# A change to a kernel

A Trainium2 kernel in raw Bass. Each change is traced through the code before it is run; then its result is given, and at the end why.

## The inputs

From the reference program:

~~~python
kernel_name = 'mk_xattn_seq_d2_seqx_r8_3dee25'
~~~

The reference program's inputs, by name, type and shape:

~~~text
x: float32 [2, 512, 128]
ctx_1024: float32 [2, 77, 128]
L0_xattn_ln1_g: float32 [128]
L0_xattn_ln1_b: float32 [128]
L0_xattn_ln2_g: float32 [128]
L0_xattn_ln2_b: float32 [128]
L0_xattn_ln3_g: float32 [128]
L0_xattn_ln3_b: float32 [128]
L0_xattn_a1_wq: float32 [128, 128]
L0_xattn_a1_wk: float32 [128, 128]
L0_xattn_a1_wv: float32 [128, 128]
L0_xattn_a1_wo: float32 [128, 128]
L0_xattn_a1_bo: float32 [128]
L0_xattn_a2_wq: float32 [128, 128]
L0_xattn_a2_wk: float32 [128, 128]
L0_xattn_a2_wv: float32 [128, 128]
L0_xattn_a2_wo: float32 [128, 128]
L0_xattn_a2_bo: float32 [128]
L0_xattn_ff_w1: float32 [128, 1024]
L0_xattn_ff_b1: float32 [1024]
L0_xattn_ff_w2: float32 [512, 128]
L0_xattn_ff_b2: float32 [128]
L0_xattn_d_q1: float32 [1]
L0_xattn_d_k1: float32 [1]
L0_xattn_d_v1: float32 [1]
L0_xattn_d_w1: float32 [1]
L0_xattn_d_q2: float32 [1]
L0_xattn_d_k2: float32 [1]
L0_xattn_d_v2: float32 [1]
L0_xattn_d_w2: float32 [1]
L1_xattn_W_qkv: float32 [128, 384]
L1_xattn_W_self_out: float32 [128, 128]
L1_xattn_W_q: float32 [128, 128]
L1_xattn_W_kv: float32 [128, 256]
L1_xattn_W_cross_out: float32 [128, 128]
L1_xattn_W1: float32 [128, 512]
L1_xattn_b1: float32 [512]
L1_xattn_W2: float32 [512, 128]
L1_xattn_b2: float32 [128]
L1_xattn_ln1_scale: float32 [128]
L1_xattn_ln1_bias: float32 [128]
L1_xattn_ln2_scale: float32 [128]
L1_xattn_ln2_bias: float32 [128]
L1_xattn_ln3_scale: float32 [128]
L1_xattn_ln3_bias: float32 [128]
~~~

## The kernel

This version passes the check below. Parts that the changes do not touch are left out, as marked.

~~~python
import struct
from contextlib import ExitStack
import concourse.bass as bass
from concourse import mybir
F32 = mybir.dt.float32
BF16 = mybir.dt.bfloat16
FP16 = mybir.dt.float16
ALU = mybir.AluOpType
ACT = mybir.ActivationFunctionType
AX = mybir.AxisListType
P = 128
B, N, M = 2, 512, 77
H, DH = 16, 8
NB = N // P
F1 = 1024
F2 = 512
NC = F2 // P
VE = DH + 1
SCALE = float(DH) ** -0.5
EPS0, EPS1 = 1e-5, 1e-6
RND = 1.5 * 2.0 ** 23
H16 = 1024.0
BIG = 1.0e30
PARTS = 3
NSH = PARTS
ROWS = 96
assert NSH + PARTS * PARTS * DH <= ROWS
ONES2 = struct.unpack("<f", struct.pack("<HH", 0x3F80, 0x3F80))[0]
HW = 5 * N // 2
KOFF = [0, N, 2 * N, N + 384]
AHEAD = 6
GH = 4
LN_NAMES = ["L0_xattn_ln1_g", "L0_xattn_ln1_b", "L0_xattn_ln2_g", "L0_xattn_ln2_b", "L0_xattn_ln3_g", "L0_xattn_ln3_b",
            "L1_xattn_ln1_scale", "L1_xattn_ln1_bias", "L1_xattn_ln2_scale", "L1_xattn_ln2_bias",
            "L1_xattn_ln3_scale", "L1_xattn_ln3_bias"]
VROWS = len(LN_NAMES) + F1 // P + F2 // P
COL_B1_0 = len(LN_NAMES)
COL_B1_1 = COL_B1_0 + F1 // P
SCALARS = ["L0_xattn_d_q1", "L0_xattn_d_k1", "L0_xattn_d_v1", "L0_xattn_d_w1",
           "L0_xattn_d_q2", "L0_xattn_d_k2", "L0_xattn_d_v2", "L0_xattn_d_w2"]
SQUARE = ["L0_xattn_a1_wq", "L0_xattn_a1_wk", "L0_xattn_a1_wv", "L0_xattn_a1_wo",
          "L0_xattn_a2_wq", "L0_xattn_a2_wk", "L0_xattn_a2_wv", "L0_xattn_a2_wo",
          "L1_xattn_W_self_out", "L1_xattn_W_q", "L1_xattn_W_cross_out"]
BIASES = ["L0_xattn_a1_bo", "L0_xattn_a2_bo", "L0_xattn_ff_b2", "L1_xattn_b2"]
def build(nc, ins, out):
    ctx = ExitStack()
    with ctx:
        def sb(name, shape, dt=F32):
            return ctx.enter_context(nc.sbuf_tensor(name, shape, dt))
        def sem(name):
            return ctx.enter_context(nc.semaphore(name))
        x = sb("x", [P, B * NB, P])
        xhat = sb("xhat", [P, B * NB, P])
        nT = sb("nT", [P, B * N])
        stats = sb("stats", [P, B * NB, 6])
        mv = sb("mv", [P, B * NB, 2])
        vareps = sb("vareps", [P, B * NB])
        rstd = sb("rstd", [P, B * NB])
        neghalf = sb("neghalf", [P, NB])
        ident = sb("ident", [P, P])
        ident16 = sb("ident16", [P, P], FP16)
        identb = sb("identb", [P, P], BF16)
        mask_qk = sb("mask_qk", [P, P], BF16)
        mask_kq = sb("mask_kq", [P, P], BF16)
        headmask = sb("headmask", [P, H])
        ones_row = sb("ones_row", [1, P])
        scal_row = sb("scal_row", [1, 8])
        scal = sb("scal", [P, 8])
        rscal = sb("rscal", [P, 8])
        lgs = sb("lgs", [P, 2])
        ods = sb("ods", [P, 2])
        vrows = sb("vrows", [VROWS, P])
        cols = sb("cols", [P, VROWS])
        wsq = {n: sb("w_" + n, [P, P]) for n in SQUARE}
        wqkv = sb("wqkv", [P, 3 * P])
        wkv = sb("wkv", [P, 2 * P])
        bias_bc = {n: sb("bc_" + n, [P, P]) for n in BIASES}
        ffw1 = sb("ffw1", [P, F1])
        ffw2 = sb("ffw2", [P, NC, P])
        w1 = sb("w1", [P, F2])
        w2 = sb("w2", [P, NC, P])
        ctx_tok = sb("ctx_tok", [M, B, P])
        ctxT = sb("ctxT", [P, B * M])
        qt = sb("qt", [P, N])
        qt2 = sb("qt2", [P, N])
        wqk = qt2[:, 0:2 * P]
        qi = sb("qi", [P, B * N], BF16)
        ki = sb("ki", [P, B * N], BF16)
        vi = sb("vi", [P, B * NB * P], BF16)
        q_st = sb("q_st", [ROWS, B * H * N], BF16)
        k_st = sb("k_st", [P, B * H * N], BF16)
        arena = sb("arena", [P, 2 * GH * HW])
        pexp = arena[:, 0:4 * N].rearrange("p (j q n) -> p j q n", j=2, q=2)
        psums = sb("psums", [P, 2, 2])
        rsum = sb("rsum", [P, 2, 2])
        prec = sb("prec", [P, 2, 2])
        nmax = sb("nmax", [P, 2, 2])
        nbias = sb("nbias", [P, 2, 2])
        share = sb("share", [P, 6 * N])
        p16 = share[:, 0:4 * N].bitcast(FP16).rearrange("p (r j q n) -> p r j q n", r=2, j=2, q=2)
        pT = share[:, 4 * N:6 * N].bitcast(BF16).rearrange("p (j q k n) -> p j q k n", j=2, q=2, k=NB)
        otok = sb("otok", [P, B, N])
        oT = xhat[:].rearrange("p n d -> p (n d)")
        k2T = sb("k2T", [P, B * M], BF16)
        k2bd = sb("k2bd", [P, B, H, M], BF16)
        v2i = sb("v2i", [M, B, P], BF16)
        kT1 = sb("kT1", [P, B * M])
        k1bd = sb("k1bd", [P, B, H, M])
        v1x = sb("v1x", [M, B * H * VE + 32])
        xs, xp0, xp1, xn0, xn1 = (arena[:, k * H * M:(k + 1) * H * M].rearrange("p (h m) -> p h m", h=H)
                                  for k in range(5))
        xpr, xnr = (xp0, xp1), (xn0, xn1)
        x16 = sb("x16", [P, H, M], FP16)
        xmax = sb("xmax", [P, H])
        xsum = sb("xsum", [P, H])
        xtmp = sb("xtmp", [P, H])
        xrec = sb("xrec", [P, 2, H])
        xpT1 = sb("xpT1", [M, H * P])
        xpT = xpT1[:, 0:H * P // 2].bitcast(BF16)
        grec = sb("grec", [P, 4 * GH])
        qp, kp = ([t[:, (3 * w) * N // 2:(3 * w + 3) * N // 2].bitcast(BF16).rearrange("p (t n) -> p t n", t=PARTS)
# ... lines 122 to 132 left out
        ps = ctx.enter_context(nc.psum_tensor("ps", [P, 8, N], F32))
        scr_q = nc.dram_tensor("scr_q", [B, PARTS, P, N], BF16, kind="Internal").ap()
        scr_k = nc.dram_tensor("scr_k", [B, 2 * PARTS - 1, P, N], BF16, kind="Internal").ap()
        scr_m = nc.dram_tensor("scr_m", [B, PARTS * H, N], BF16, kind="Internal").ap()
# ... lines 137 to 154 left out
        ctx_Ts = sem("ctx_Ts")
        x_scores, x_max, x_sub, x_exp, x_chain, x_norm, x_16, x_T, x_evac, x_pv = (sem("x_" + n) for n in
            ["scores", "max", "sub", "exp", "chain", "norm", "16", "T", "evac", "pv"])
        y_scores, y_max, y_sub, y_exp, y_T, y_evac, y_pv, y_ox, y_oT, y_rec, y_norm = (sem("y_" + n) for n in
# ... lines 159 to 171 left out
        def tok(b):
            return slice(NB * b, NB * b + NB)
        def feat(b):
            return slice(N * b, N * b + N)
        def glue_banks(stage, b):
            if stage == 1:
                return 6 + b, 6 + b
            if stage == 4 and b == 1:
                return 7, 7
            return 4 * b, 4 * b + 1
        def after_attention(g):
            return [1, 2, 4, 5][g // B]
        def bank16(k):
            return ps[:, k, :].bitcast(FP16)
        @block.sync
        def _(sp):
            xv = ins["x"].rearrange("b (n p) d -> p (b n) d", p=P)
            def row(n, r):
                return sp.dma_start(vrows[r:r + 1, :], ins[n].rearrange("(a n) -> a n", a=1))
# ... lines 191 to 194 left out
            for n in ["L0_xattn_a1_wq", "L0_xattn_a1_wk", "L0_xattn_a1_wv"]:
                sp.dma_start(wsq[n][:], ins[n]).then_inc(ld["w_a1"], 16)
            sp.dma_start(ctx_tok[:], ins["ctx_1024"].rearrange("b m d -> m b d")).then_inc(ld["ctx"], 16)
            for n in ["L0_xattn_a2_wk", "L0_xattn_a2_wv"]:
                sp.dma_start(wsq[n][:], ins[n]).then_inc(ld["w_ctx"], 16)
            sp.dma_start(wkv[:], ins["L1_xattn_W_kv"]).then_inc(ld["w_ctx"], 16)
            for r in range(2, len(LN_NAMES)):
# ... lines 202 to 206 left out
            for n in BIASES:
                sp.dma_start(bias_bc[n][:], ins[n].partition_broadcast(P)).then_inc(ld["bias"], 16)
            for n in ["L0_xattn_a1_wo", "L0_xattn_a2_wo"]:
                sp.dma_start(wsq[n][:], ins[n]).then_inc(ld["wo"], 16)
            sp.dma_start(wsq["L0_xattn_a2_wq"][:], ins["L0_xattn_a2_wq"]).then_inc(ld["w_a2"], 16)
            sp.dma_start(ffw1[:], ins["L0_xattn_ff_w1"]).then_inc(ld["ff"], 16)
            sp.dma_start(ffw2[:], ins["L0_xattn_ff_w2"].rearrange("(c p) n -> p c n", p=P)).then_inc(ld["ff"], 16)
            sp.dma_start(wqkv[:], ins["L1_xattn_W_qkv"]).then_inc(ld["l1a"], 16)
            for n in ["L1_xattn_W_self_out", "L1_xattn_W_q", "L1_xattn_W_cross_out"]:
                sp.dma_start(wsq[n][:], ins[n]).then_inc(ld["l1a"], 16)
            sp.dma_start(w1[:], ins["L1_xattn_W1"]).then_inc(ld["l1b"], 16)
            sp.dma_start(w2[:], ins["L1_xattn_W2"].rearrange("(c p) n -> p c n", p=P)).then_inc(ld["l1b"], 16)
# ... lines 219 to 263 left out
            def rstd_of(g):
                b = g % B
                pool.wait_ge(ln_var, g + 1)
                pool.tensor_tensor(rstd[:, tok(b)], vareps[:, tok(b)], neghalf[:], ALU.pow).then_inc(ln_rstd, 1)
# ... lines 268 to 294 left out
            def block_diagonal(src, dst):
                for b in range(B):
                    pool.tensor_tensor(dst[:, b], src[:, b * M:(b + 1) * M].unsqueeze(1).to_broadcast([P, H, M]),
                                       headmask[:].unsqueeze(2).to_broadcast([P, H, M]), ALU.mult).then_inc(c_bd, 1)
# ... lines 299 to 304 left out
            def quantise_heads(first, last):
                with pool.Fori(first, last) as k:
                    for r in range(2):
                        for j in range(2):
                            quantise(2 * k + r, r, j)
# ... lines 310 to 312 left out
            def normalise(v, r):
                pool.wait_ge(x_chain, 3 * v + 3)
                if not (isinstance(v, int) and v < 2):
                    pool.wait_ge(x_16, v - 1)
                pool.nop(nofuse=True)
                pool.tensor_tensor(xnr[r], xpr[r], xrec[:, r, :].unsqueeze(2).to_broadcast([P, H, M]), ALU.mult)\
                    .then_inc(x_norm, 1)
# ... lines 320 to 335 left out
            block_diagonal(kT1, k1bd)
            rstd_of(8)
            rstd_of(9)
            rstd_of(10)
            rstd_of(11)
        @block.scalar
        def _(act):
            for k, n in enumerate(SCALARS):
                act.dma_start(scal_row[0:1, k:k + 1], ins[n].rearrange("(a n) -> a n", a=1)).then_inc(ld["scal"], 16)
            def norm_out(g):
                s, b = g // B, g % B
                act.wait_ge(ln_T, g + 1)
                if g == 0:
                    act.wait_ge(consts_dve, 1)
                nc.scalar.activation(nT[:, feat(b)], ps[:, glue_banks(s, b)[0], :], ACT.Identity,
                                     bias=cols[:, 2 * s + 1:2 * s + 2], scale=cols[:, 2 * s:2 * s + 1])\
                    .then_inc(ln_out, 1)
            def out_T(g):
                b = g % B
                bank = glue_banks(after_attention(g), b)[0]
                act.wait_ge(o_T, g + 1)
                nc.scalar.activation(oT[:, feat(b)], ps[:, bank, :], ACT.Copy).then_inc(o_Ts, 1)
            def integers(n, dst, rows=P, width=N):
                act.wait_ge(qclip, n)
                nc.scalar.activation(dst, qt2[0:rows, 0:width], ACT.Copy, bias=-RND).then_inc(q_int, 1)
            act.wait_ge(k_ident, 4)
            nc.scalar.activation(ident16[:], ident[:], ACT.Copy).then_inc(k_ids, 1)
            nc.scalar.activation(identb[:], ident[:], ACT.Copy).then_inc(k_ids, 1)
            norm_out(0)
            integers(1, qi[:, feat(0)])
            norm_out(1)
            integers(2, ki[:, feat(0)])
            integers(3, vi[:, feat(0)])
            act.wait_ge(k_head, 3)
            act.wait_ge(q_int, 2)
            def mask_k0(first, last):
                for h in range(first, last):
                    nc.scalar.activation(k_st[:, h * N:(h + 1) * N], ki[:, feat(0)], ACT.Copy,
                                         scale=headmask[:, h:h + 1]).then_inc(a_mask, 1)
            mask_k0(0, 1)
            integers(4, qi[:, feat(1)])
            act.wait_ge(ctx_T, 1)
            nc.scalar.activation(ctxT[:], ps[:, 4, 0:B * M], ACT.Copy).then_inc(ctx_Ts, 1)
            mask_k0(1, 2)
            integers(5, ki[:, feat(1)])
            mask_k0(2, 3)
            integers(6, vi[:, feat(1)])
            act.wait_ge(cols_all, 1)
            nc.scalar.activation(cols[:, 2:VROWS], ps[:, 0, 162:160 + VROWS], ACT.Copy).then_inc(c_kv1, 1)
            nc.scalar.activation(kT1[:], ps[:, 0, 0:B * M], ACT.Copy).then_inc(c_kv1, 1)
            act.wait_ge(k_rest, 6)
            nc.scalar.activation(v1x[:, 0:B * H * VE].rearrange("m (r e) -> m r e", e=VE)[:, :, 0:DH],
                                 ps[0:M, 0, 256:512].rearrange("m (r e) -> m r e", e=DH), ACT.Copy).then_inc(c_kv1, 1)
            integers(7, k2T[:], width=B * M)
            integers(8, v2i[:].rearrange("m b n -> m (b n)"), rows=M, width=B * P)
            mask_k0(3, H // 2)
            def exps(i, j):
                u = 2 * i + j
                act.wait_ge(a_max, u + 1)
                nc.scalar.activation(nbias[:, j, :], nmax[:, j, :], ACT.Copy, scale=lgs[:, 0:1]).then_inc(a_bias, 1)
                act.wait_ge(a_bias, u + 1)
                if not (isinstance(i, int) and i == 0):
                    act.wait_ge(a_quant, u - 1)
                for q in range(2):
                    nc.scalar.activation(pexp[:, j, q, :], ps[:, 2 * j + q, :], ACT.Exp,
                                         bias=nbias[:, j, q:q + 1], scale=lgs[:, 0:1],
                                         accum_out=psums[:, j, q:q + 1]).then_inc(a_exp, 1)
            for j in range(2):
                exps(0, j)
            def exp_scores(first, last):
                with act.Fori(first, last) as i:
                    for j in range(2):
                        exps(i, j)
            exp_scores(1, 20)
            out_T(0)
            exp_scores(20, 26)
            norm_out(2)
            exp_scores(26, 28)
            integers(9, qi[:, feat(0)])
            exp_scores(28, B * H)
            def cross_exp(v, r):
                act.wait_ge(x_sub, v + 1)
                if not (isinstance(v, int) and v < 2):
                    act.wait_ge(x_norm, v - 1)
                nc.scalar.activation(xpr[r], xs, ACT.Exp, scale=lgs[:, 1:2]).then_inc(x_exp, 1)
            def cross_16(v, r):
                act.wait_ge(x_norm, v + 1)
                if not (isinstance(v, int) and v == 0):
                    act.wait_ge(x_T, v)
                nc.scalar.activation(x16[:], xnr[r], ACT.Copy, bias=H16).then_inc(x_16, 1)
            cross_exp(0, 0)
            out_T(1)
            cross_exp(1, 1)
            cross_16(0, 0)
            cross_exp(2, 0)
            cross_16(1, 1)
            norm_out(3)
            cross_exp(3, 1)
            integers(10, qi[:, feat(1)])
            cross_16(2, 0)
            with act.Fori(2, NB) as k:
                cross_exp(2 * k, 0)
                cross_16(2 * k - 1, 1)
                cross_exp(2 * k + 1, 1)
                cross_16(2 * k, 0)
            out_T(2)
            cross_16(B * NB - 1, 1)
            norm_out(4)
            out_T(3)
            for b in range(B):
                for c in range(NC):
                    n = NC * b + c
                    act.wait_ge(f_mm, n + 1)
                    if n >= 2:
                        act.wait_ge(f_mul, n - 1)
                    nc.scalar.activation(gact[:, c % 2, :], ps[:, 4 * b + 2 * (c % 2), :], ACT.Gelu,
                                         bias=cols[:, COL_B1_0 + NC + c:COL_B1_0 + NC + c + 1]).then_inc(f_act, 1)
                if b == 0:
                    norm_out(5)
            for b in range(B):
                norm_out(6 + b)
                for w, dst in enumerate([qp[b], kp[b]]):
                    act.wait_ge(proj_done, 8 + 3 * b + w + 1)
                    nc.scalar.activation(dst[:, 0, :], ps[:, 4 * b + 1 + w, :], ACT.Copy).then_inc(s_hi, 1)
                for w, dst in enumerate([qp[b], kp[b]]):
                    act.wait_ge(s_r, 2 * b + w + 1)
                    nc.scalar.activation(dst[:, 1, :], res[:, w, :], ACT.Copy).then_inc(s_mid, 1)
            def shift_rows(b):
                act.wait_ge(m_T, b + 1)
                if b == 1:
                    act.wait_ge(m_scr, 16)
                nc.scalar.activation(nmT[:], ps[0:PARTS * H, 0, :].bitcast(BF16)[:, 0:N], ACT.Copy).then_inc(m_Ts, 1)
            def exp_T(i, g, group, r):
                if g == 0 and not (isinstance(group, int) and group < 2):
                    act.wait_ge(p_pv, group - 1)
                act.wait_ge(p_scores, 3 * i + 1)
                nc.scalar.activation(pt1[:, r, g, 0:N], ps[:, 2, :], ACT.Exp, scale=SCALE).then_inc(p_exp, 1)
                act.wait_ge(p_scores, 3 * i + 2)
                nc.scalar.activation(pt1[:, r, g, N:2 * N], ps[:, 3, :], ACT.Exp, scale=SCALE).then_inc(p_exp, 1)
                act.wait_ge(p_scores, 3 * i + 3)
                nc.scalar.activation(pt1[:, r, g, 2 * N:HW], ps[:, 4, 0:N // 2], ACT.Exp, scale=SCALE)\
                    .then_inc(p_exp, 1)
            def copy_out(group, r):
                act.wait_ge(p_pv, group + 1)
                if not (isinstance(group, int) and group == 0):
                    act.wait_ge(p_T, group)
                nc.scalar.activation(ox[:], ps[:, 5 + r, :], ACT.Copy).then_inc(p_ox, 1)
            def exp_heads(group, r, first=0, last=GH):
                for g in range(first, last):
                    exp_T(GH * group + g, g, group, r)
                    if g == 2 and not (isinstance(group, int) and group == 0):
                        copy_out(group - 1, 1 - r)
            def copy_q(b):
                act.wait_ge(proj_done, 14 + b + 1)
                nc.scalar.activation(gact[:, b, :], ps[:, glue_banks(4, b)[1], :], ACT.Copy).then_inc(y_q, 1)
            shift_rows(0)
            exp_heads(0, 0)
            exp_heads(1, 1)
            exp_heads(2, 0)
            exp_heads(3, 1, last=1)
            shift_rows(1)
            exp_heads(3, 1, first=1)
            exp_heads(4, 0)
            exp_heads(5, 1, last=2)
            out_T(4)
            exp_heads(5, 1, first=2)
            exp_heads(6, 0, last=3)
            norm_out(8)
            exp_heads(6, 0, first=3)
            exp_heads(7, 1, last=1)
            copy_q(0)
            exp_heads(7, 1, first=1)
            copy_out(2 * GH - 1, 1)
            out_T(5)
            def cross1_exp(v, r):
                act.wait_ge(y_sub, v + 1)
                if not (isinstance(v, int) and v < 2):
                    act.wait_ge(y_T, 4 * v - 4)
                nc.scalar.activation(xpr[r], xs, ACT.Exp, scale=SCALE).then_inc(y_exp, 1)
            def cross1_copy(v):
                if not (isinstance(v, int) and v == 0):
                    act.wait_ge(y_pv, v)
                for k in range(4):
                    act.wait_ge(y_T, 4 * v + k + 1)
                    nc.scalar.activation(xpT1[:, GH * k * P:GH * (k + 1) * P], ps[0:M, 4 + k % 2, :], ACT.Copy)\
                        .then_inc(y_evac, 1)
            def cross1_ox(v):
                act.wait_ge(y_pv, v + 1)
                if not (isinstance(v, int) and v == 0):
                    act.wait_ge(y_oT, v)
                nc.scalar.activation(ox[:], ps[:, 6, :], ACT.Copy).then_inc(y_ox, 1)
# ... lines 527 to 537 left out
            with act.Fori(2, NB) as k:
                for r in range(2):
                    cross1_copy(2 * k + r - 1)
                    cross1_ox(2 * k + r - 2)
                    cross1_exp(2 * k + r, r)
            out_T(6)
            cross1_copy(B * NB - 1)
            cross1_ox(B * NB - 2)
            norm_out(10)
            cross1_ox(B * NB - 1)
            def relu(b):
                for c in range(NC):
                    act.wait_ge(g_mm, NC * b + c + 1)
                    nc.scalar.activation(gg[:, c, feat(b)], ps[:, 4 * b + c, :], ACT.Relu,
                                         bias=cols[:, COL_B1_1 + c:COL_B1_1 + c + 1]).then_inc(g_act, 1)
            relu(0)
            out_T(7)
            norm_out(11)
            relu(1)
        @block.tensor
        def _(pe):
            mm = nc.tensor.matmul
            def norm_T(g):
                b = g % B
                pe.wait_ge(ln_xhat, g + 1)
                for n in range(NB):
                    t = pe.transpose(ps[:, glue_banks(g // B, b)[0], n * P:(n + 1) * P], xhat[:, NB * b + n, :],
                                     ident[:])
                t.then_inc(ln_T, 1)
            def project(b, bank, w):
                return mm(ps[:, bank, :], w, nT[:, feat(b)], start=True, stop=True)
            def project_tok(b, bank, w):
                for n in range(NB):
                    t = mm(ps[:, bank, n * P:(n + 1) * P], nT[:, N * b + n * P:N * b + (n + 1) * P], w,
                           start=True, stop=True)
                return t
            def out_T(g):
                b = g % B
                bank = glue_banks(after_attention(g), b)[0]
                if g < 4:
                    pe.wait_ge(o_tok, g + 1)
                elif g < 6:
                    pe.wait_ge(p_norm, GH * (b + 1))
                else:
                    pe.wait_ge(y_norm, NB * (b + 1))
                for n in range(NB):
                    t = pe.transpose(ps[:, bank, n * P:(n + 1) * P], otok[:, b, n * P:(n + 1) * P], ident[:])
                t.then_inc(o_T, 1)
            def out_proj(g, w):
                b = g % B
                bank = glue_banks(after_attention(g), b)[1]
                pe.wait_ge(o_Ts, g + 1)
                for n in range(NB):
                    t = mm(ps[:, bank, n * P:(n + 1) * P], oT[:, N * b + n * P:N * b + (n + 1) * P], w,
                           start=True, stop=True)
                t.then_inc(o_wo, 1)
# ... lines 594 to 600 left out
            for b in range(B):
# ... lines 602 to 604 left out
                pe.wait_ge(ln_out, b + 1)
                project(b, 4 * b + 1, wsq["L0_xattn_a1_wq"][:]).then_inc(proj_done, 1)
                project(b, 4 * b + 2, wsq["L0_xattn_a1_wk"][:]).then_inc(proj_done, 1)
                project_tok(b, 4 * b + 3, wsq["L0_xattn_a1_wv"][:]).then_inc(proj_done, 1)
            pe.wait_ge(ld["ctx"], 16)
            for b in range(B):
# ... lines 611 to 613 left out
            pe.wait_ge(ctx_Ts, 1)
            mm(ps[:, 4, 0:B * M], wsq["L0_xattn_a2_wk"][:], ctxT[:], start=True, stop=True)
            for b in range(B):
                t = mm(ps[0:M, 4, 256 + b * P:256 + (b + 1) * P], ctxT[:, b * M:(b + 1) * M], wsq["L0_xattn_a2_wv"][:],
                       start=True, stop=True)
            t.then_inc(c_ready, 1)
# ... lines 620 to 631 left out
                elif i < H:
                    pe.wait_ge(a_mask_hi, i + 1 - H // 2)
                else:
                    pe.wait_ge(a_mask1, i - H + 1)
                for q in range(2):
                    if u >= 2:
                        pe.wait_ge(a_exp, 2 * u + q - 3)
                    at = b * N + (2 * j + q) * P
                    mm(ps[:, 2 * j + q, :], qi[:, at:at + P], k_st[:, i * N:(i + 1) * N],
                       start=True, stop=True).then_inc(a_scores, 1)
            def transposes(u):
                i, j = u // 2, u % 2
                pe.wait_ge(a_quant, u + 1)
                if u >= 2:
                    pe.wait_ge(a_evac, u - 1)
                for q in range(2):
                    for k in range(NB):
                        at = (q * NB + k) * P
                        t = pe.transpose(bank16(4 + j)[:, at:at + P], p16[:, i % 2, j, q, k * P:(k + 1) * P],
                                         ident16[:])
                t.then_inc(a_T, 1)
            def pv(u):
                i, j = u // 2, u % 2
                b, h = i // H, i % H
                pe.wait_ge(a_evac, u + 1)
                for q in range(2):
                    for k in range(NB):
                        at = (2 * j + q) * P + h * DH
                        w = (NB * b + k) * P + h * DH
                        t = mm(ps[:, 6 + b, at:at + DH], pT[:, j, q, k, :], vi[:, w:w + DH],
                               start=(k == 0), stop=(k == NB - 1))
                t.then_inc(a_pv, 1)
            pe.wait_ge(q_int, 3)
            pe.wait_ge(c_kv1, 3)
            pe.wait_ge(k_ids, 2)
            pe.wait_ge(k_rest, 6)
            def project_q0(b):
                pe.wait_ge(ld["w_a2"], 16)
                pe.wait_ge(ln_out, 2 + b + 1)
                project(b, glue_banks(1, b)[1], wsq["L0_xattn_a2_wq"][:]).then_inc(proj_done, 1)
            def cross_scores(v):
                if v:
                    pe.wait_ge(x_sub, v)
                for k in range(4):
                    t = mm(ps[:, k, 0:GH * M], qi[:, v * P:(v + 1) * P],
                           k2bd[:, v // NB, 4 * k:4 * k + 4, :], start=True, stop=True)
                t.then_inc(x_scores, 1)
            def cross_T(v):
                pe.wait_ge(x_16, v + 1)
                if v:
                    pe.wait_ge(x_evac, v)
                for h in range(H):
                    t = pe.transpose(bank16(4 + h // 8)[0:M, (h % 8) * P:(h % 8 + 1) * P], x16[:, h, :], ident16[:])
                t.then_inc(x_T, 1)
            def cross_pv(v):
                pe.wait_ge(x_evac, v + 1)
                for h in range(H):
                    at = (v % NB) * P + h * DH
                    t = mm(ps[:, 6 + v // NB, at:at + DH], xpT[:, h * P:(h + 1) * P],
                           v2i[:, v // NB, h * DH:(h + 1) * DH], start=True, stop=True)
                t.then_inc(x_pv, 1)
            UNITS = 2 * B * H
            for u in range(UNITS + 4):
                if u < UNITS:
                    scores(u)
                if u == 3:
                    pe.wait_ge(q_int, 8)
                if 3 <= u < UNITS + 3:
                    transposes(u - 3)
                if u >= 4:
                    pv(u - 4)
                if u == 38:
                    pe.wait_ge(ld["wo"], 32)
                    out_T(0)
                if u == 40:
                    out_proj(0, wsq["L0_xattn_a1_wo"][:])
                if u == 49:
                    norm_T(2)
                if u == 53:
                    project_q0(0)
                if u == UNITS + 2:
                    pe.wait_ge(a_exp, 2 * UNITS)
                    pe.wait_ge(c_bd, 2)
                    pe.wait_ge(q_int, 9)
                    cross_scores(0)
            out_T(1)
            pe.wait_ge(a_evac, UNITS)
            for v in range(1, B * NB + 3):
                if v == NB:
                    pe.wait_ge(q_int, 10)
                if v < B * NB:
                    cross_scores(v)
                if v == 1:
                    out_proj(1, wsq["L0_xattn_a1_wo"][:])
                if v >= 3:
                    cross_pv(v - 3)
                if v == B * NB:
                    pe.wait_ge(x_sub, B * NB)
                    out_T(2)
                if 2 <= v < B * NB + 2:
                    cross_T(v - 2)
                if v == 2:
                    norm_T(3)
                if v == 3:
                    project_q0(1)
                if v == B * NB:
                    out_proj(2, wsq["L0_xattn_a2_wo"][:])
                if v == B * NB + 1:
                    norm_T(4)
            pe.wait_ge(ld["ff"], 32)
            def first_product(b, chunks):
                pe.wait_ge(ln_out, 4 + b + 1)
                for c in chunks:
                    n = NC * b + c
                    if c >= 2:
                        pe.wait_ge(f_mul, n - 1)
                    mm(ps[:, 4 * b + 2 * (c % 2), :], ffw1[:, F2 + c * P:F2 + (c + 1) * P], nT[:, feat(b)],
                       start=True, stop=True)
                    mm(ps[:, 4 * b + 2 * (c % 2) + 1, :], ffw1[:, c * P:(c + 1) * P], nT[:, feat(b)],
                       start=True, stop=True).then_inc(f_mm, 1)
            def second_product(b, w):
                for n in range(NB):
                    for c in range(NC):
                        t = mm(ps[:, 4 * b, n * P:(n + 1) * P], gg[:, c, N * b + n * P:N * b + (n + 1) * P], w[:, c, :],
                               start=(c == 0), stop=(c == NC - 1))
                return t
            def project_qkv(b):
                pe.wait_ge(ld["l1a"], 16 * 4)
                pe.wait_ge(ln_out, 6 + b + 1)
                for w in range(2):
                    project(b, 4 * b + 1 + w, wqk[:, w * P:(w + 1) * P]).then_inc(proj_done, 1)
                project_tok(b, 4 * b + 3, wqkv[:, 2 * P:3 * P]).then_inc(proj_done, 1)
            out_T(3)
            first_product(0, (0, 1))
            out_proj(3, wsq["L0_xattn_a2_wo"][:])
            first_product(0, (2, 3))
            norm_T(5)
            pe.wait_ge(f_mul, NC)
            second_product(0, ffw2).then_inc(f_out, 1)
            first_product(1, range(NC))
            norm_T(6)
            pe.wait_ge(s_w, 1)
            project_qkv(0)
            pe.wait_ge(f_mul, 2 * NC)
            second_product(1, ffw2).then_inc(f_out, 1)
            norm_T(7)
            project_qkv(1)
            def max_scores(i, blocks):
                for q in blocks:
                    n = (q + 1) * P
                    bank, ring = (q, NB) if i < H + AHEAD else (q % 2, 2)
                    if NB * i + q >= ring:
                        pe.wait_ge(m_max, NB * i + q + 1 - ring)
                    mm(ps[:, bank, 0:n], q_st[:, i * N + q * P:i * N + n], k_st[0:ROWS, i * N:i * N + n],
                       start=True, stop=False)
                    mm(ps[:, bank, q * P:n], identb[:], mask_qk[:], start=False, stop=True).then_inc(m_scores, 1)
            def shift_T(b):
                pe.wait_ge(m_parts, b + 1)
                for q in range(NB):
                    t = pe.transpose(ps[0:PARTS * H, 0, :].bitcast(BF16)[:, q * P:(q + 1) * P],
                                     nmp[:, q].rearrange("p t h -> p (t h)"), identb[:])
                t.then_inc(m_T, 1)
            def project_q(b):
                pe.wait_ge(ln_out, 8 + b + 1)
                project(b, glue_banks(4, b)[1], wsq["L1_xattn_W_q"][:]).then_inc(proj_done, 1)
            def scores_T(i, blocks):
                for k in blocks:
                    n = N - k * P
                    if k < 3 and i:
                        pe.wait_ge(p_exp, 3 * i - 2 + k)
                    bank, at = [(2, 0), (3, 0), (4, 0), (3, N - P)][k]
                    mm(ps[:, bank, at:at + n], k_st[0:ROWS, i * N + k * P:i * N + (k + 1) * P],
                       q_st[:, i * N + k * P:(i + 1) * N], start=True, stop=False)
                    t = mm(ps[:, bank, at:at + P], identb[:], mask_kq[:], start=False, stop=True)
                    if k != 1:
                        t.then_inc(p_scores, 1)
            def pv1(group, blocks):
                b, r = group // GH, group % 2
                for k in blocks:
                    if k == 0:
                        pe.wait_ge(p_exp, 3 * GH * (group + 1))
                        if group >= 2:
                            pe.wait_ge(p_ox, group - 1)
                    for g in range(GH):
# ... lines 816 to 821 left out
            def out_T1(group):
                pe.wait_ge(p_ox, group + 1)
                if group:
                    pe.wait_ge(p_norm, group)
                for q in range(NB):
                    t = pe.transpose(ps[:, 7, q * P:(q + 1) * P], ox[:, q * P:(q + 1) * P], ident[:])
                t.then_inc(p_T, 1)
# ... lines 829 to 838 left out
            pe.wait_ge(m_Ts, 1)
            for i in range(H, H + AHEAD):
                max_scores(i, range(NB))
            pe.wait_ge(s_v, 2)
            pe.wait_ge(s_lo, 4)
            pe.wait_ge(m_max, NB * (H + AHEAD))
            pe.wait_ge(m_row, 16)
            for i in range(B * H):
                if i + AHEAD < H:
                    max_scores(i + AHEAD + H, (0, 1))
                if i == H - 4:
                    shift_T(1)
                if i == H:
                    pe.wait_ge(m_row, 32)
                scores_T(i, (0, 1, 3))
                if i + AHEAD < H:
                    max_scores(i + AHEAD + H, (2, 3))
                scores_T(i, (2,))
                if i >= GH and i % GH < 3:
# ... lines 858 to 860 left out
                if i == H + 4:
                    out_T(4)
                if i == H + 6:
                    out_proj(4, wsq["L1_xattn_W_self_out"][:])
                if i == H + 9:
                    norm_T(8)
# ... lines 867 to 870 left out
            def cross1_scores(v):
                if v:
                    pe.wait_ge(y_sub, v)
                for k in range(4):
                    t = mm(ps[:, k, 0:GH * M], gact[:, v // NB, (v % NB) * P:(v % NB + 1) * P],
                           k1bd[:, v // NB, 4 * k:4 * k + 4, :], start=True, stop=True)
                t.then_inc(y_scores, 1)
            def cross1_T(v):
                pe.wait_ge(y_exp, v + 1)
                for k in range(4):
                    if v or k >= 2:
                        pe.wait_ge(y_evac, 4 * v + k - 1)
                    for g in range(GH):
                        t = pe.transpose(ps[0:M, 4 + k % 2, g * P:(g + 1) * P], xpr[v % 2][:, GH * k + g, :], ident[:])
                    t.then_inc(y_T, 1)
            def cross1_pv(v):
                pe.wait_ge(y_evac, 4 * v + 4)
                if v:
                    pe.wait_ge(y_ox, v)
                for k in range(4):
                    for g in range(GH):
                        h = 4 * k + g
                        w = ((v // NB) * H + h) * VE
                        t = mm(ps[32 * g:32 * g + 32, 6, k * P:(k + 1) * P], v1x[:, w:w + 32],
                               xpT1[:, h * P:(h + 1) * P], start=True, stop=True,
                               skip_group_check=True)
                t.then_inc(y_pv, 1)
            def cross1_oT(v):
                pe.wait_ge(y_ox, v + 1)
                if v:
                    pe.wait_ge(y_norm, v)
                else:
                    pe.wait_ge(y_q, 2)
                for k in range(4):
                    t = pe.transpose(ps[:, 7, k * P:(k + 1) * P], ox[:, k * P:(k + 1) * P], ident[:])
                t.then_inc(y_oT, 1)
            pe.wait_ge(c_bd, 4)
            pe.wait_ge(y_q, 1)
            for v in range(B * NB + 3):
# ... lines 910 to 913 left out
                if v == 0:
                    out_T(5)
                    out_proj(5, wsq["L1_xattn_W_self_out"][:])
                if 2 <= v < B * NB + 2:
                    cross1_pv(v - 2)
                if v == B * NB:
                    pe.wait_ge(y_sub, B * NB)
                    out_T(6)
                if 1 <= v < B * NB + 1:
                    cross1_T(v - 1)
# ... lines 924 to 926 left out
                if v == B * NB:
                    out_proj(6, wsq["L1_xattn_W_cross_out"][:])
                if v >= 3:
                    cross1_oT(v - 3)
                if v == B * NB + 1:
                    norm_T(10)
            def first_product1(b):
                pe.wait_ge(ln_out, 10 + b + 1)
                for c in range(NC):
                    mm(ps[:, 4 * b + c, :], w1[:, c * P:(c + 1) * P], nT[:, feat(b)], start=True, stop=True)\
                        .then_inc(g_mm, 1)
            pe.wait_ge(ld["l1b"], 32)
            first_product1(0)
            out_T(7)
            out_proj(7, wsq["L1_xattn_W_cross_out"][:])
            pe.wait_ge(g_act, NC)
            second_product(0, w2).then_inc(g_out, 1)
# ... lines 944 to 948 left out
        def _(dve):
# ... lines 950 to 952 left out
            def constants():
                dve.wait_ge(cols_ps, 2)
                nc.vector.tensor_copy(scal[:], ps[:, 6, 0:8]).then_inc(consts_dve, 1)
                dve.wait_ge(consts_dve, 2)
                nc.vector.reciprocal(rscal[:], scal[:]).then_inc(consts_dve, 1)
                nc.vector.scalar_tensor_tensor(out=lgs[:], in0=sv[:, 0, :], scalar=SCALE, in1=sv[:, 1, :],
                                               op0=ALU.mult, op1=ALU.mult).then_inc(consts_dve, 1)
                tt(ods[:], sv[:, 2, :], sv[:, 3, :], ALU.mult).then_inc(consts_dve, 1)
                dve.wait_ge(consts_dve, 5)
            def norm_stats(g, eps):
                b = g % B
                if g < B:
                    dve.wait_ge(ld["x%d" % b], 16)
                else:
                    dve.wait_ge(res_ready, g - B + 1)
                for n in range(NB):
                    t = nc.vector.bn_stats(stats[:, NB * b + n, :], x[:, NB * b + n, :])
                t.then_inc(ln_chain, 1)
                dve.wait_ge(ln_chain, 2 * g + 1)
                for n in range(NB):
                    t = nc.vector.bn_aggr(mv[:, NB * b + n, :], stats[:, NB * b + n, :])
                t.then_inc(ln_chain, 1)
                dve.wait_ge(ln_chain, 2 * g + 2)
                ts(vareps[:, tok(b)], mv[:, tok(b), 1], eps, None, ALU.add).then_inc(ln_var, 1)
            def norm_apply(g):
                b = g % B
                dve.wait_ge(ln_rstd, g + 1)
                for n in range(NB):
                    k = NB * b + n
                    t = ts(xhat[:, k, :], x[:, k, :], mv[:, k, 0:1], rstd[:, k:k + 1], ALU.subtract, ALU.mult)
                t.then_inc(ln_xhat, 1)
            def quantise(src, r, rows, n):
                if quantisations[0]:
                    dve.wait_ge(qclip, quantisations[0])
                ts(qt[0:rows, 0:n], src, r, RND, ALU.mult, ALU.add).then_inc(qchain, 1)
                dve.wait_ge(qchain, quantisations[0] + 1)
                if quantisations[0]:
                    dve.wait_ge(q_int, quantisations[0])
                ts(qt2[0:rows, 0:n], qt[0:rows, 0:n], RND - 128.0, RND + 127.0, ALU.max, ALU.min).then_inc(qclip, 1)
                quantisations[0] += 1
            def residual(b, bank_view):
                return tt(x[:, tok(b), :], bank_view, x[:, tok(b), :], ALU.add).then_inc(res_ready, 1)
            def add_bias(b, name, norms, count):
                dve.wait_ge(ln_xhat, norms)
                bc = bias_bc[name][:].unsqueeze(1).to_broadcast([P, NB, P])
                tt(x[:, tok(b), :], x[:, tok(b), :], bc, ALU.add).then_inc(bias_in, 1)
                dve.wait_ge(bias_in, count)
# ... lines 1000 to 1020 left out
            def row_max(i, j):
                dve.wait_ge(a_scores, 4 * i + 2 * j + 2)
                if not (isinstance(i, int) and i == 0):
                    dve.wait_ge(a_bias, 2 * i + j - 1)
                nc.vector.tensor_reduce(nmax[:, j, :], ps[:, 2 * j:2 * j + 2, :], AX.X, ALU.max, negate=True)\
                    .then_inc(a_max, 1)
            def row_rec(i, j):
                dve.wait_ge(a_exp, 4 * i + 2 * j + 2)
                if not (isinstance(i, int) and i == 0):
                    dve.wait_ge(a_scaled, 2 * i + j - 1)
                nc.vector.reciprocal(rsum[:, j, :], psums[:, j, :]).then_inc(a_rec, 1)
            def evacuate(i, j):
                dve.wait_ge(a_T, 2 * i + j + 1)
                if not (isinstance(i, int) and i == 0):
                    dve.wait_ge(a_pv, 2 * i + j - 1)
                ts(pT[:, j], bank16(4 + j), H16, 255.0, ALU.subtract, ALU.min).then_inc(a_evac, 1)
            def mask_k1(i):
                ts(k_st[:, bass.ds((H + i) * N, N)], ki[:, feat(1)], headmask[:, bass.ds(i, 1)], None, ALU.mult)\
                    .then_inc(a_mask1, 1)
            def step(i, full=True):
                row_max(i, 0)
                row_rec(i - 1, 1)
                if full:
                    evacuate(i - 2, 1)
                row_max(i, 1)
                row_rec(i, 0)
                evacuate(i - 1, 0)
            row_max(0, 0)
            row_max(0, 1)
            row_rec(0, 0)
            dve.wait_ge(q_int, 5)
            mask_k1(0)
            step(1, False)
            mask_k1(1)
            step(2)
            mask_k1(2)
            with dve.Fori(3, H) as i:
                step(i)
                mask_k1(i)
            def steps(first, last):
                with dve.Fori(first, last) as i:
                    step(i)
            def output0(b, stage):
                ts(otok[:, b, :], ps[:, 6 + b, :], ods[:, stage:stage + 1], None, ALU.mult).then_inc(o_tok, 1)
            def quantise_q0(b):
                dve.wait_ge(proj_done, 6 + b + 1)
                quantise(ps[:, glue_banks(1, b)[1], :], rscal[:, 4:5], P, N)
            steps(H, 19)
            dve.wait_ge(a_pv, 2 * H)
            output0(0, 0)
            steps(19, 21)
            dve.wait_ge(o_wo, 1)
            residual(0, ps[:, 6, :])
            norm_stats(2, EPS0)
            steps(21, 24)
            norm_apply(2)
            add_bias(0, BIASES[1], 3, 3)
            steps(24, 28)
            quantise_q0(0)
            steps(28, B * H)
            row_rec(B * H - 1, 1)
            evacuate(B * H - 2, 1)
            evacuate(B * H - 1, 0)
            evacuate(B * H - 1, 1)
            s_view = ps[:, 0:4, 0:4 * M].rearrange("p k (h m) -> p k h m", h=4)
            def heads4(t):
                return t.rearrange("p (k h) m -> p k h m", k=4)
            def bc(t):
                return t[:].rearrange("p (k h) -> p k h", k=4).unsqueeze(3).to_broadcast([P, 4, 4, M])
            def shifted(v, scores_sem, max_sem, exp_sem, sub_sem):
                dve.wait_ge(scores_sem, v + 1)
                nc.vector.tensor_reduce(xmax[:].rearrange("p (k h) -> p k h", k=4), s_view, AX.X, ALU.max)\
                    .then_inc(max_sem, 1)
                dve.wait_ge(max_sem, v + 1)
                if not (isinstance(v, int) and v == 0):
                    dve.wait_ge(exp_sem, v)
                tt(heads4(xs), s_view, bc(xmax), ALU.subtract).then_inc(sub_sem, 1)
            def cross_rec(v, r):
                dve.wait_ge(x_exp, v + 1)
                nc.vector.tensor_reduce(xsum[:], xpr[r], AX.X, ALU.add).then_inc(x_chain, 1)
                dve.wait_ge(x_chain, 3 * v + 1)
                ts(xtmp[:], xsum[:], scal[:, 7:8], None, ALU.mult).then_inc(x_chain, 1)
                dve.wait_ge(x_chain, 3 * v + 2)
                if not (isinstance(v, int) and v < 2):
                    dve.wait_ge(x_norm, v - 1)
                nc.vector.reciprocal(xrec[:, r, :], xtmp[:]).then_inc(x_chain, 1)
            def cross_evac(v):
                dve.wait_ge(x_T, v + 1)
                if not (isinstance(v, int) and v == 0):
                    dve.wait_ge(x_pv, v)
                ts(xpT.rearrange("m (k n) -> m k n", k=2), ps[0:M, 4:6, :].bitcast(FP16), H16, 255.0,
                   ALU.subtract, ALU.min).then_inc(x_evac, 1)
            def cross_step(v, r, full=True):
                shifted(v, x_scores, x_max, x_exp, x_sub)
                cross_rec(v - 1, 1 - r)
                if full:
                    cross_evac(v - 2)
            shifted(0, x_scores, x_max, x_exp, x_sub)
            dve.wait_ge(a_pv, 2 * B * H)
            output0(1, 0)
            cross_step(1, 1, False)
            dve.wait_ge(o_wo, 2)
            residual(1, ps[:, 7, :])
            norm_stats(3, EPS0)
            cross_step(2, 0)
            norm_apply(3)
            add_bias(1, BIASES[1], 4, 4)
            cross_step(3, 1)
            quantise_q0(1)
            with dve.Fori(2, NB) as k:
                cross_step(2 * k, 0)
                cross_step(2 * k + 1, 1)
            output0(0, 1)
            cross_rec(B * NB - 1, 1)
            cross_evac(B * NB - 2)
            dve.wait_ge(o_wo, 3)
            residual(0, ps[:, 1, :])
            norm_stats(4, EPS0)
            cross_evac(B * NB - 1)
            norm_apply(4)
            dve.wait_ge(x_pv, B * NB)
            output0(1, 1)
            add_bias(0, BIASES[2], 5, 5)
            def gate(b, c):
                dve.wait_ge(f_act, NC * b + c + 1)
                nc.vector.scalar_tensor_tensor(out=gg[:, c, feat(b)], in0=ps[:, 4 * b + 2 * (c % 2) + 1, :],
                                               scalar=cols[:, COL_B1_0 + c:COL_B1_0 + c + 1],
                                               in1=gact[:, c % 2, :], op0=ALU.add, op1=ALU.mult).then_inc(f_mul, 1)
            def split(b):
                for w, dst in enumerate([qp[b], kp[b]]):
                    if b:
                        dve.wait_ge(s_mid, w + 1)
                    dve.wait_ge(s_hi, 2 * b + w + 1)
                    tt(res[:, w, :], ps[:, 4 * b + 1 + w, :], dst[:, 0, :], ALU.subtract).then_inc(s_r, 1)
                for w, dst in enumerate([qp[b], kp[b]]):
                    dve.wait_ge(s_mid, 2 * b + w + 1)
                    tt(dst[:, 2, :], res[:, w, :], dst[:, 1, :], ALU.subtract).then_inc(s_lo, 1)
                dve.wait_ge(proj_done, 8 + 3 * b + 3)
                nc.vector.tensor_copy(v1[:, NB * H * VE * b:NB * H * VE * (b + 1)]
                                      .rearrange("p (r e) -> p r e", e=VE)[:, :, 0:DH],
                                      ps[:, 4 * b + 3, :].rearrange("p (r e) -> p r e", e=DH)).then_inc(s_v, 1)
            gate(0, 0)
            gate(0, 1)
            dve.wait_ge(o_wo, 4)
            residual(1, ps[:, 5, :])
            norm_stats(5, EPS0)
            gate(0, 2)
            norm_apply(5)
            gate(0, 3)
            add_bias(1, BIASES[2], 6, 6)
            gate(1, 0)
            dve.wait_ge(f_out, 1)
            residual(0, ps[:, 0, :])
            norm_stats(6, EPS1)
            gate(1, 1)
            norm_apply(6)
            gate(1, 2)
            gate(1, 3)
            split(0)
            dve.wait_ge(f_out, 2)
            residual(1, ps[:, 4, :])
            norm_stats(7, EPS1)
            norm_apply(7)
            split(1)
            nmflat = nm[:].rearrange("p b n -> p (b n)")
            def max1(i, b, banks):
                for q in range(NB):
                    dve.wait_ge(m_scores, NB * i + q + 1)
                    nc.vector.tensor_reduce(nmflat[:, bass.ds(i + (NB - 1) * H * b + H * q, 1)],
                                            ps[:, q % banks, 0:(q + 1) * P], AX.X, ALU.max, negate=True)\
                        .then_inc(m_max, 1)
            def shift_parts(b):
                src = nm[:, b].rearrange("p (q h) -> p q h", q=NB)
                r = nm_r[:, b].rearrange("p (q h) -> p q h", q=NB)
                dve.wait_ge(m_max, NB * H * (b + 1))
                if b == 1:
                    dve.wait_ge(m_T, 1)
                nc.vector.tensor_copy(nmp[:, :, 0, :], src).then_inc(m_chain, 1)
                dve.wait_ge(m_chain, 3 * b + 1)
                tt(r, src, nmp[:, :, 0, :], ALU.subtract).then_inc(m_chain, 1)
                dve.wait_ge(m_chain, 3 * b + 2)
                nc.vector.tensor_copy(nmp[:, :, 1, :], r).then_inc(m_chain, 1)
                dve.wait_ge(m_chain, 3 * b + 3)
                tt(nmp[:, :, 2, :], r, nmp[:, :, 1, :], ALU.subtract).then_inc(m_parts, 1)
            o4 = ps[:, 7, :].rearrange("p (q g e) -> p q g e", q=4, e=32)
            grec4 = grec[:].rearrange("p (q g) -> p q g", q=4)
            def group_out(group, b):
                dve.wait_ge(p_T, group + 1)
                nc.vector.reciprocal(grec4, o4[:, :, :, DH]).then_inc(p_rec, 1)
                dve.wait_ge(p_rec, group + 1)
                dst = otok[:, b, :].rearrange("p (q r) -> p q r", q=NB)
                at = (group - b * GH) * GH * DH
                tt(dst[:, :, bass.ds(at, GH * DH)].rearrange("p q (g e) -> p q g e", e=DH), o4[:, :, :, 0:DH],
                   grec4.unsqueeze(3).to_broadcast([P, NB, GH, DH]), ALU.mult).then_inc(p_norm, 1)
            with dve.Fori(0, H) as i:
                max1(i, 0, NB)
            shift_parts(0)
            with dve.Fori(H, H + AHEAD) as i:
                max1(i, 1, NB)
            with dve.Fori(H + AHEAD, 2 * H - 2) as i:
                max1(i, 1, 2)
            group_out(0, 0)
# ... lines 1223 to 1235 left out
            def cross1_out(v):
                dve.wait_ge(y_oT, v + 1)
                nc.vector.reciprocal(grec4, o4[:, :, :, DH]).then_inc(y_rec, 1)
                dve.wait_ge(y_rec, v + 1)
                tt(oflat[:, bass.ds(v * P, P)].rearrange("p (k g e) -> p k g e", k=4, e=DH), o4[:, :, :, 0:DH],
                   grec4.unsqueeze(3).to_broadcast([P, 4, GH, DH]), ALU.mult).then_inc(y_norm, 1)
            def cross1_step(v):
                shifted(v, y_scores, y_max, y_exp, y_sub)
                if not (isinstance(v, int) and v < 4):
                    cross1_out(v - 4)
            shifted(0, y_scores, y_max, y_exp, y_sub)
            dve.wait_ge(o_wo, 6)
            residual(1, ps[:, 7, :])
# ... lines 1249 to 1272 left out
_INS = ["x", "ctx_1024"] + LN_NAMES + SCALARS + SQUARE + BIASES + [
    "L0_xattn_ff_w1", "L0_xattn_ff_b1", "L0_xattn_ff_w2", "L1_xattn_W_qkv", "L1_xattn_W_kv",
    "L1_xattn_W1", "L1_xattn_b1", "L1_xattn_W2"]
def kernel(**inputs):
    import numpy as _np
    import concourse.bacc as _bacc
    from concourse.bass_utils import run_bass_kernel_spmd as _run
    nc = _bacc.Bacc("TRN2", target_bir_lowering=False, num_devices=1)
    arrays, args = {}, {}
    for name in _INS:
        a = _np.ascontiguousarray(inputs[name])
        arrays[f"in_{name}"] = a
        args[name] = nc.dram_tensor(f"in_{name}", a.shape, mybir.dt.from_np(a.dtype), kind="ExternalInput").ap()
    out = nc.dram_tensor("out_x", (B, N, P), F32, kind="ExternalOutput").ap()
# ... lines 1287 to 1290 left out
~~~

## The check

Each version is built for the chip and then run in the instruction-level simulator with its race detector on. The run must end, and the outputs must be finite and agree with the reference within bounds. A version can fail by a data race, a semaphore race, a deadlock, NaN or inf, wrong values, a read of memory that it has not written, or a refusal by the build. The simulator fills memory that was never written with NaN and refuses most reads of bytes that still belong to an earlier tile.

## Change 1, to the kernel above

~~~diff
--- before.py
+++ after.py
@@ -28,7 +28,7 @@
 ONES2 = struct.unpack("<f", struct.pack("<HH", 0x3F80, 0x3F80))[0]
 HW = 5 * N // 2
 KOFF = [0, N, 2 * N, N + 384]
-AHEAD = 6
+AHEAD = 5
 GH = 4
 LN_NAMES = ["L0_xattn_ln1_g", "L0_xattn_ln1_b", "L0_xattn_ln2_g", "L0_xattn_ln2_b", "L0_xattn_ln3_g", "L0_xattn_ln3_b",
             "L1_xattn_ln1_scale", "L1_xattn_ln1_bias", "L1_xattn_ln2_scale", "L1_xattn_ln2_bias",
@@ -423,8 +423,8 @@
                 if not (isinstance(v, int) and v == 0):
                     act.wait_ge(x_T, v)
                 nc.scalar.activation(x16[:], xnr[r], ACT.Copy, bias=H16).then_inc(x_16, 1)
+            out_T(1)
             cross_exp(0, 0)
-            out_T(1)
             cross_exp(1, 1)
             cross_16(0, 0)
             cross_exp(2, 0)
@@ -719,10 +719,10 @@
             for v in range(1, B * NB + 3):
                 if v == NB:
                     pe.wait_ge(q_int, 10)
+                if v == 1:
+                    out_proj(1, wsq["L0_xattn_a1_wo"][:])
                 if v < B * NB:
                     cross_scores(v)
-                if v == 1:
-                    out_proj(1, wsq["L0_xattn_a1_wo"][:])
                 if v >= 3:
                     cross_pv(v - 3)
                 if v == B * NB:
@@ -1115,13 +1115,13 @@
                 cross_rec(v - 1, 1 - r)
                 if full:
                     cross_evac(v - 2)
-            shifted(0, x_scores, x_max, x_exp, x_sub)
             dve.wait_ge(a_pv, 2 * B * H)
             output0(1, 0)
-            cross_step(1, 1, False)
+            shifted(0, x_scores, x_max, x_exp, x_sub)
             dve.wait_ge(o_wo, 2)
             residual(1, ps[:, 7, :])
             norm_stats(3, EPS0)
+            cross_step(1, 1, False)
             cross_step(2, 0)
             norm_apply(3)
             add_bias(1, BIASES[1], 4, 4)
~~~

### Trace

1. The hunks in order.
 - Hunk 1: AHEAD 6 to 5. It touches the PE `max_scores` schedule, PSUM banks 0-3, `m_max`, `m_scores`, and the bounds of two DVE `Fori` loops.
 - Hunk 2 (ACT): `out_T(1)` moves ahead of `cross_exp(0, 0)`: bank 7, oT, `o_T`, `o_Ts`.
 - Hunk 3 (PE): at v=1 `out_proj(1)` moves ahead of `cross_scores(1)`: bank 7, `o_wo`, then banks 0-3, `x_sub`.
 - Hunk 4 (DVE): `output0(1, 0)` now precedes `shifted(0)`; the residual and `norm_stats(3)` precede `cross_step(1)`.

2. Head coverage under AHEAD=5. PE's pre-loop runs `range(H, H + AHEAD)`, heads 16..20. In the main loop `if i + AHEAD < H` holds for i=0..10, giving heads `i + AHEAD + H` = 21..31. DVE runs `Fori(H, H + AHEAD)` over 16..20 with four banks, then 21..29 with two. Heads 30 and 31 on DVE fall in left-out lines, and the bound 2H-2 did not change. Producer and consumer agree on the bank switch at 21.

3. Can the ring change overwrite an unread bank? `pe.wait_ge(m_max, NB * (H + AHEAD))` is 84, exactly heads 0..20. It stands before `scores_T(0)` first uses banks 2, 3 and 4. Head 21, q=0 writes bank 0 and needs m_max >= 83; q=1 needs 84. Head 21, q=2 needs 85, the reduction of q=0 from the same bank. Last, head 31, q=3 needs 126, the reduction of its q=1. No bank is reused early.

4. Could the later maxima deadlock against `group_out(0, 0)`? DVE does heads up to 29 first; head 29 is scored at i=8. It then waits p_T 1. PE's pv1 blocks for group 0 fall at i=4..6 by `i >= GH and i % GH < 3`; the call for `out_T1` is left out. Head 30, q=2 at i=9 needs m_max 121, after `group_out(0, 0)`. Before the change that demand came at i=8, so PE has now issued more, not less. Heads 30 and 31 finish scoring at i=10, ahead of `shift_T(1)` at i=H-4=12, which waits m_parts 2. ACT's `shift_rows(1)` sits after head 12's exponentials, consistent with that.

5. Does ACT's early `out_T(1)` wait on something behind it? It needs o_T 2, from PE `out_T(1)`, which needs o_tok 2 from `output0(1, 0)`. That waits a_pv 64. PE issues `cross_scores(0)` at u=66 without an x_sub wait, and pv(63) at u=67; pv(63) needs a_evac 64, already issued on DVE. None needs x_sub or x_exp, so the chain is acyclic. Under the old DVE order the result would be the same.

6. PE then runs `out_proj(1)` on o_Ts 2 and raises o_wo to 2, then `cross_scores(1)` waits x_sub 1. DVE's `shifted(0)` needs only x_scores 1, issued at u=66, and it precedes the o_wo wait. Closed without a cycle.

7. DVE's next trips. `residual(1)` follows o_wo 2 and `norm_stats(3)` waits res_ready 2. `cross_step(1)` needs x_scores 2 and x_exp 1: PE supplies the first after x_sub 1, ACT the second. `cross_step(2)` needs x_scores 3 (PE v=2, x_sub 2), x_exp 2 and, in `cross_evac(0)`, x_T 1. `cross_T(0)` comes before `norm_T(3)` on PE, and its x_16 1 follows `cross_exp(1)`. Then `norm_apply(3)` releases `norm_T(3)`.

8. Pool's placement of `rstd_of(3)` is left out. ln_var 4 now arrives before x_chain 3 rather than after, and neither DVE producer waits on ln_rstd in between. Either placement that served the old order is served.

9. Memory. xs lies over pexp; `shifted(0)` still follows all of `evacuate`, hence a_T 64 and a_quant 64, and is now later. Bank 7 passes from pv to output0 (a_pv), to transposes (o_tok), to ACT (o_T), to out_proj (o_Ts), to residual (o_wo), to `norm_T(3)` (ln_xhat 4). The PSUM page of the Trainium skill asks for semaphores per bank and quadrant; each handover has one. Banks 0-3 go to `cross_scores(1)` only after x_sub 1.

10. Same-engine reuse of xmax: the second reduction waits x_scores 2, which follows x_sub 1, so the earlier reader has completed. xs is rewritten after x_exp 1. Middle trips k=2,3 of the DVE loop are untouched, and counts of every semaphore are the same totals.

11. Forecast: no fault found. The riskiest new access is the two-bank ring starting at head 21, closed by the m_max 84 wait; what remains is any unseen use of AHEAD.

Verdict before the run: it passes the check (chance of passing: 90 in 100).

### Result

The version passed the check.

## Why change 1 passed

A near version deadlocked:

~~~text
DeadlockException: Deadlock detected!
simulate(): machine quiescent with 51 timeline(s) still parked — deadlock:
  core 0 I-125: parked on SemWait { wait: SyncWait { sync_type: semaphore, id: 204, ant_name: Some("m_Ts"), wait_mode: sem_ge_imm, wait_value: Some(2), wait_reg: None }, receive_overhead_ns: 0 }
  core 0 I-3588: parked on SemWait { wait: SyncWait { sync_type: semaphore, id: 200, ant_name: Some("m_max"), wait_mode: sem_ge_imm, wait_value: Some(121), wait_reg: None }, receive_overhead_ns: 29 }
[cut]
~~~

From that version to this one:

~~~diff
--- before.py
+++ after.py
@@ -29,5 +29,5 @@
 HW = 5 * N // 2
 KOFF = [0, N, 2 * N, N + 384]
-AHEAD = 8
+AHEAD = 5
 GH = 4
 LN_NAMES = ["L0_xattn_ln1_g", "L0_xattn_ln1_b", "L0_xattn_ln2_g", "L0_xattn_ln2_b", "L0_xattn_ln3_g", "L0_xattn_ln3_b",
@@ -424,6 +424,6 @@
                     act.wait_ge(x_T, v)
                 nc.scalar.activation(x16[:], xnr[r], ACT.Copy, bias=H16).then_inc(x_16, 1)
+            out_T(1)
             cross_exp(0, 0)
-            out_T(1)
             cross_exp(1, 1)
             cross_16(0, 0)
@@ -720,8 +720,8 @@
                 if v == NB:
                     pe.wait_ge(q_int, 10)
+                if v == 1:
+                    out_proj(1, wsq["L0_xattn_a1_wo"][:])
                 if v < B * NB:
                     cross_scores(v)
-                if v == 1:
-                    out_proj(1, wsq["L0_xattn_a1_wo"][:])
                 if v >= 3:
                     cross_pv(v - 3)
@@ -1116,11 +1116,11 @@
                 if full:
                     cross_evac(v - 2)
-            shifted(0, x_scores, x_max, x_exp, x_sub)
             dve.wait_ge(a_pv, 2 * B * H)
             output0(1, 0)
-            cross_step(1, 1, False)
+            shifted(0, x_scores, x_max, x_exp, x_sub)
             dve.wait_ge(o_wo, 2)
             residual(1, ps[:, 7, :])
             norm_stats(3, EPS0)
+            cross_step(1, 1, False)
             cross_step(2, 0)
             norm_apply(3)
~~~

The tightest place is the loop between DVE and PE around `group_out(0, 0)`. DVE reduces heads up to 29 in `with dve.Fori(H + AHEAD, 2 * H - 2) as i:`, then waits `p_T` 1 before it reduces heads 30 and 31. PE must therefore finish group 0's `pv1` and `out_T1` before it needs a maximum of head 30.

`AHEAD` decides this through `max_scores(i + AHEAD + H, (2, 3))`. Block q=2 of head 30 waits `m_max` 4·30 + 2 + 1 − 2 = 121, the value in the message.

With `AHEAD = 8` that block comes at i=6. It stands before the `pv1` section guarded by `if i >= GH and i % GH < 3`, which covers i=4, 5 and 6. PE stops with group 0 unfinished, DVE waits for `p_T` 1, and 121 never arrives. The party waiting for `m_Ts` 2 is likely downstream, since `shift_parts(1)` needs all the maxima.

With `AHEAD = 5` the block comes at i=9, after group 0's section; the passing kernel's 6 put it at i=8. The rule comes from the code's in-order waits, and the message supplies the stuck value. The reordered cross-attention hunks stay acyclic because `output0(1, 0)` and `shifted(0)` need only work PE has already issued.

On a chip. No chip run of this version is shown, and a pass in the simulator leaves that open.

The trace in hindsight. The forecast was right. Step 4 decided it: it found the `p_T` 1 wait ahead of head 30, the demand for `m_max` 121, and its move from i=8 to i=9. Steps 2 and 3 recount correctly: heads 16 to 20, then 21 to 31, with waits 83, 84, 85 and 126. Step 4 rests partly on the left-out `out_T1` call, and step 8 on the left-out Pool placement of `rstd_of(3)`. The pass settles both doubts for the simulator, as well as the doubt about an unseen use of `AHEAD`. The closing step ranked the two-bank ring as the riskiest access; the near run shows the tighter dependency was the one in step 4.

To carry over. When a look-ahead distance changes, compute the iteration at which the producer first needs a result that the consumer makes only after another wait, and check that this wait's own producer is issued earlier on the same queue.
